# A change to a kernel

A Trainium2 kernel in Tile. Each change is traced through the code before it is run; then its result is given, and at the end why.

## The inputs

From the reference program:

~~~python
kernel_name = 'mk_cond_resid_d1_seqx_r4_586c96'
~~~

The reference program's inputs, by name, type and shape:

~~~text
x: float32 [128, 64, 1024]
cond_512: float32 [128, 128]
L0_cond_weights: float32 [4, 64, 64, 3]
L0_cond_biases: float32 [4, 64]
L0_cond_mod_w: float32 [4, 64, 128]
L0_cond_mod_b: float32 [4, 64]
~~~

## The kernel

This version passes the check below.

~~~python
from contextlib import ExitStack
import concourse.bass as bass
import concourse.tile as tile
from concourse import mybir
from concourse._compat import with_exitstack
F32 = mybir.dt.float32
AF = mybir.ActivationFunctionType
ALU = mybir.AluOpType
PSUM = bass.MemoryType.PSUM
NL = 4
C = 64
K = 3
EPS = 1e-8
SCALE = 1.0 / float((C * K**2) ** 0.5)
BLUR2 = [x / 32.0 for x in (1.0, 6.0, 15.0, 20.0, 15.0, 6.0, 1.0)]
@with_exitstack
def kernel_body(
    ctx: ExitStack,
    tc: tile.TileContext,
    x: bass.AP,
    x_ends: bass.AP,
    params_s: bass.AP,
    params_io: bass.AP,
    params_oi: bass.AP,
    out: bass.AP,
    out_ends: bass.AP,
):
    nc = tc.nc
    NP, P, NXC = x.shape
    B = 2 * NP
    NQ = B // 4
    HB = B // 2
    NT = 9
    T, Bo = slice(0, C), slice(C, P)
    HALF = (T, Bo)
    nc_v, nc_a, nc_g = nc.vector, nc.scalar, nc.gpsimd
    ctx.enter_context(tc.manual_schedule())
    const = ctx.enter_context(tc.tile_pool(name="const", bufs=1))
    setup = ctx.enter_context(tc.tile_pool(name="setup", bufs=2))
    wd_pool = ctx.enter_context(tc.tile_pool(name="wd_pool", bufs=4))
    s_pool = ctx.enter_context(tc.tile_pool(name="s_pool", bufs=4))
    r_pool = ctx.enter_context(tc.tile_pool(name="r_pool", bufs=4))
    wf_pool = ctx.enter_context(tc.tile_pool(name="wf_pool", bufs=3))
    tpool = ctx.enter_context(tc.tile_pool(name="tpool", bufs=4))
    mpool = ctx.enter_context(tc.tile_pool(name="mpool", bufs=2))
    gpool = ctx.enter_context(tc.tile_pool(name="gpool", bufs=2))
    opool = ctx.enter_context(tc.tile_pool(name="opool", bufs=4))
    ps_conv = ctx.enter_context(tc.tile_pool(name="ps_conv", bufs=2, space=PSUM))
    ps_w = ctx.enter_context(tc.tile_pool(name="ps_w", bufs=1, space=PSUM))
    ps_y = ctx.enter_context(tc.tile_pool(name="ps_y", bufs=1, space=PSUM))
    NM = NL * C
    par_s = const.tile([P, NM + B + 2 * NL], F32, name="par_s")
    par_io = const.tile([P, (NL + 1) * K * C], F32, name="par_io")
    par_oi = const.tile([P, NL * K * C + C], F32, name="par_oi")
    nc.sync.dma_start(par_s, params_s)
    nc.scalar.dma_start(par_io[T], params_io)
    nc.sync.dma_start(par_io[Bo], params_io)
    for rows in HALF:
        nc.sync.dma_start(par_oi[rows], params_oi)
    mwT = par_s[:, :NM].rearrange("s (l c) -> s l c", l=NL)
    styT = par_s[:, NM : NM + B]
    mb = par_s[:, NM + B : NM + B + NL]
    bb = par_s[:, NM + B + NL :]
    wio = par_io[:, : NL * K * C].rearrange("i (l k o) -> i l k o", l=NL, k=K)
    w1r = par_io[:, NL * K * C :].rearrange("i (k o) -> i k o", k=K)
    woi = par_oi[:, : NL * K * C].rearrange("o (l k i) -> o l k i", l=NL, k=K)
    idn = par_oi[:, NL * K * C :]
    NX = 4
    PL = NXC // 3
    Xs = [const.tile([P, NXC], F32, name=f"X{i}") for i in range(NX)]
    def load(p, planes=slice(0, 3)):
        if p < NP:
            at = slice(planes.start * PL, planes.stop * PL)
            nc.sync.dma_start(Xs[p % NX][:, at], x[p, :, at])
    one = const.tile([P, 1], F32, name="one")
    eps = const.tile([P, 1], F32, name="eps")
    Z = const.tile([P, 512], F32, name="Z")
    E = const.tile([P, NT, C], F32, name="E")
    w1s = const.tile([P, K + 1, K, C], F32, name="w1s")
    nc_v.memset(one, 1.0)
    nc_v.memset(Z, 0.0)
    nc_v.memset(eps, EPS)
    nc_a.activation(one, one, AF.Sqrt)
    for p in range(NX):
        load(p)
    Xe = const.tile([P, B, 8], F32, name="Xe")
    def unit(pool, name):
        if pool is ps_w:
            return [pool.tile([P, 512], F32, tag=f"u{r}", name=f"{name}_{r}") for r in range(2)]
        t = pool.tile([P, 2, 512], F32, tag="u", name=name)
        return [t[:, r, :] for r in range(2)]
    NB = 170
    Y = ps_y.tile([P, 2, 512], F32, name="Y")
    Y2 = {}
    def y_bank(p, s):
        return Y2[p][s] if p in Y2 else Y[:, s]
    def zeros_to_y(sets, n, p=0):
        for i in range(sets):
            rows = HALF[i % 2]
            for cols in HALF:
                nc.tensor.matmul(
                    y_bank(p, i % 2)[cols, :n], Z[rows, :C], Z[rows, :n], start=True, stop=True
                )
    sc, ssq, var, dm, nw = (
        const.tile([P, NL, B], F32, name=n) for n in ("sc", "ssq", "var", "dm", "nw")
    )
    wsq = const.tile([P, NL, K, C], F32, name="wsq")
    q2 = const.tile([P, NL, C], F32, name="q2")
    mbs = const.tile([P, NL], F32, name="mbs")
    def by_layer(ps, bs):
        n = bs.stop - bs.start
        return ps[:, : NL * n].rearrange("c (l b) -> c l b", l=NL)
    def mod_matmul(bs, ps):
        for l in range(NL):
            for cols in HALF:
                nc.tensor.matmul(
                    by_layer(ps, bs)[cols, l], mwT[:, l], styT[:, bs], start=True, stop=True
                )
    def mod_scale(bs, src, of=None):
        of = of or bs
        m = mbs[:, :, None].to_broadcast([P, NL, bs.stop - bs.start])
        src = by_layer(src, of)[:, :, bs.start - of.start : bs.stop - of.start]
        nc_v.scalar_tensor_tensor(sc[:, :, bs], src, SCALE, m, op0=ALU.mult, op1=ALU.add)
        nc_v.tensor_mul(ssq[:, :, bs], sc[:, :, bs], sc[:, :, bs])
    def var_matmul(bs, ps):
        for l in range(NL):
            for cols in HALF:
                nc.tensor.matmul(
                    by_layer(ps, bs)[cols, l], q2[T, l, :], ssq[T, l, bs], start=True, stop=True
                )
    def var_root(bs, src):
        nc_a.activation(nw[:, :, bs], by_layer(src, bs), AF.Sqrt, bias=eps)
        nc_v.tensor_scalar(var[:, :, bs], by_layer(src, bs), EPS, None, op0=ALU.add)
    def var_inverse(bs, ls=slice(0, NL)):
        nc_v.reciprocal(dm[:, ls, bs], nw[:, ls, bs])
    d2 = const.tile([P, 16], F32, name="d2")
    n2 = const.tile([P, 16], F32, name="n2")
    def newton(v, y, n):
        nc_v.tensor_mul(n, y, v)
        nc_v.scalar_tensor_tensor(n, n, -0.5, y, op0=ALU.mult, op1=ALU.mult)
        nc_v.scalar_tensor_tensor(y, n, 1.5, y, op0=ALU.add, op1=ALU.mult)
    def first_inverse(bs):
        nc_v.reciprocal(d2, nw[:, 2, bs])
        newton(var[:, 2, bs], d2, n2)
    def var_newton(bs, ls=slice(0, NL)):
        newton(var[:, ls, bs], dm[:, ls, bs], nw[:, ls, bs])
    ALT, ODD, DOWN = slice(0, 4, 2), slice(1, 4, 2), (slice(3, 4), slice(1, 2))
    tA, tB, tC, t0, t02, t3 = (
        const.tile([P, NQ, 2], F32, name=n) for n in ("tA", "tB", "tC", "t0", "t02", "t3")
    )
    def table(eng, t, bs, upper, lower, src, mul):
        qs = slice(bs.start // 4, bs.stop // 4)
        for rows, sel in ((T, upper), (Bo, lower)):
            sel = sel if isinstance(sel, tuple) else (sel,)
            n = 2 // len(sel)
            for i, s in enumerate(sel):
                v = src.rearrange("c (q s) -> c q s", s=4)[rows, :, s]
                dst = t[rows, qs, n * i : n * (i + 1)]
                if isinstance(mul, float):
                    eng.tensor_scalar_mul(dst, v, mul)
                else:
                    m = mul.rearrange("c (q s) -> c q s", s=4)[rows, :, s]
                    eng.tensor_mul(dst, v, m)
    def table_A(bs, d):
        table(nc_v, tA, bs, slice(0, 4, 3), slice(1, 3), sc[:, 3, bs], d)
    def table_B(bs):
        table(nc_g, tB, bs, ALT, DOWN, sc[:, 2, bs], sc[:, 1, bs])
    def table_0(bs):
        table(nc_g, t0, bs, ALT, ODD, sc[:, 0, bs], 1.0)
    def table_02(bs):
        table(nc_g, t02, bs, ALT, ODD, sc[:, 0, bs], -2.0)
    def table_C(bs):
        table(nc_g, tC, bs, slice(0, 2), slice(2, 4), dm[:, 1, bs], dm[:, 0, bs])
    def table_3(bs):
        table(nc_g, t3, bs, ALT, ODD, dm[:, 3, bs], var[:, 3, bs])
    def blur_scale():
        for i in range(K + 1):
            nc_a.activation(w1s[:, i], w1r, AF.Copy, scale=BLUR2[i])
    def blur_matmul(ps):
        for b in range(len(BLUR2)):
            w = w1s[:, min(b, len(BLUR2) - 1 - b)]
            for r, rows in enumerate(HALF):
                both = b % 2 == r
                src = w[rows, 0::2] if both else w[rows, 1]
                at = (b if both else b + 1) // 2
                for cols in HALF:
                    nc.tensor.matmul(
                        ps[r][cols, C * at : C * (at + 1 + both)],
                        idn[rows],
                        src,
                        start=(b == 0),
                        stop=(b == len(BLUR2) - 1),
                        skip_group_check=True,
                    )
    def blur_copy(ps, engs):
        for r, (i, j) in enumerate(((0, 5), (5, NT))):
            dst, src = E[:, i:j].rearrange("c e i -> c (e i)"), ps[r][:, : (j - i) * C]
            if engs[r] is nc_a:
                nc_a.copy(dst, src)
            else:
                engs[r].tensor_copy(dst, src)
    w3 = wio[:, 3]
    Wq = {}
    chain = {}
    def scaled_copy(eng, dst, src, f):
        if eng is nc_a:
            nc_a.activation(dst, src, AF.Copy, scale=f)
        else:
            eng.tensor_scalar(dst, src, f, None, op0=ALU.mult)
    def scale3(q, engs=(nc_a, nc_a)):
        wd = []
        for j in range(2):
            t = wd_pool.tile([P, K * C], F32, tag="wd", name=f"wd{q}_{j}")
            scaled_copy(
                engs[j], t, w3.rearrange("c k o -> c (k o)"), tA[:, q, j : j + 1]
            )
            wd.append(t)
        chain[q] = wd
    def stage1(q, pool=None, engs=(nc_a, nc_a), between=None):
        wd = chain[q]
        ps = unit(pool or ps_w, f"psS{q}")
        for k in range(K):
            for r, rows in enumerate(HALF):
                for c, cols in enumerate(HALF):
                    src = wd[c if r == 0 else 1 - c]
                    nc.tensor.matmul(
                        ps[r][cols, k * C : (k + K) * C],
                        woi[rows, 2, k, :],
                        src[rows, :],
                        start=(k == 0),
                        stop=(k == K - 1),
                        skip_group_check=True,
                    )
        if between:
            between()
        st = []
        for r in range(2):
            t = s_pool.tile([P, 5, C], F32, tag="S", name=f"S{q}_{r}")
            scaled_copy(
                engs[r], t.rearrange("c a o -> c (a o)"), ps[r][:, : 5 * C], tB[:, q, r : r + 1]
            )
            st.append(t)
        chain[q] = st
        return ps
    def stage2(q, pool=None, engs=(nc_a, nc_a), between=None):
        st = chain[q]
        ps = unit(pool or ps_w, f"psR{q}")
        for n, e in enumerate((-2, -1, 0, 1, 2, 3, 4, 5, 6)):
            if e % 2 == 0:
                a, lo, m = slice(0, 5, 2), e // 2 + 1, 3
            else:
                a, lo, m = slice(1, 4, 2), (e + 3) // 2, 2
            for r, rows in enumerate(HALF):
                for c, cols in enumerate(HALF):
                    src = st[c if r == 0 else 1 - c]
                    nc.tensor.matmul(
                        ps[r][cols, lo * C : (lo + m) * C],
                        E[rows, e // 2 + 1 + (e % 2) * 5, :],
                        src[rows, a, :],
                        start=(n == 0),
                        stop=(n == 8),
                        skip_group_check=True,
                    )
        if between:
            between()
        rt = []
        for r in range(2):
            t = r_pool.tile([P, 7, C], F32, tag="R", name=f"R{q}_{r}")
            scaled_copy(
                engs[r], t.rearrange("c t o -> c (t o)"), ps[r][:, : 7 * C], tC[:, q, r : r + 1]
            )
            rt.append(t)
        chain[q] = rt
        return ps
    def stage3(q, part, pool=None, engs=(nc_a, nc_a)):
        rt = chain[q]
        ps = unit(pool or ps_w, f"psW{q}_{part}")
        if part == 0:
            Wq[q] = (
                wf_pool.tile([P, 2, NT, C], F32, tag="Wf", name=f"Wf{q}"),
                wf_pool.tile([P, 3, 2, K, C], F32, tag="H", name=f"H{q}"),
            )
        W = Wq[q][0]
        t_lo, t_hi = ((0, 5), (5, 9))[part]
        order = (0, 1, 2) if part == 0 else (2, 1, 0)
        for k in order:
            lo, hi = max(t_lo, k), min(t_hi, 7 + k)
            for r, rows in enumerate(HALF):
                for c, cols in enumerate(HALF):
                    nc.tensor.matmul(
                        ps[r][cols, (lo - t_lo) * C : (hi - t_lo) * C],
                        woi[rows, 0, k, :],
                        rt[c][rows, lo - k : hi - k, :],
                        start=(k == order[0]),
                        stop=(k == order[-1]),
                        skip_group_check=True,
                    )
        for r in range(2):
            one, two = t0[:, q, r : r + 1], t02[:, q, r : r + 1]
            p3 = ps[r][:, : 6 * C].rearrange("c (g t o) -> c g t o", g=2, t=K)
            if part == 0:
                w3_ = W[:, r, :6, :].rearrange("c (g t) o -> c g t o", t=K)
                scaled_copy(engs[r], w3_[:, :, :2], p3[:, :, :2], one)
                scaled_copy(engs[r], W[:, r, 2, :], ps[r][:, 2 * C : 3 * C], two)
            else:
                scaled_copy(engs[r], W[:, r, 5:9:3, :], p3[:, :, 0], two)
                scaled_copy(
                    engs[r],
                    W[:, r, 6:8, :].rearrange("c t o -> c (t o)"),
                    ps[r][:, C : 3 * C],
                    one,
                )
        return ps
    def residual(q):
        W = Wq[q][0]
        for r in range(2):
            v = W[:, r, 4, :]
            nc_v.scalar_tensor_tensor(v, idn, t3[:, q, r : r + 1], v, op0=ALU.mult, op1=ALU.add)
    def combine(q):
        W, H_ = Wq[q]
        chain.pop(q)
        a, b, c = (W[:, :, i::K, :] for i in range(K))
        h1, h2, h3 = (H_[:, i] for i in range(3))
        nc_v.scalar_tensor_tensor(h2, c, -0.5, a, op0=ALU.mult, op1=ALU.add)
        residual(q)
        nc_v.scalar_tensor_tensor(h3, c, -1.5, h2, op0=ALU.mult, op1=ALU.add)
        nc_v.tensor_add(h1, h2, b)
        nc_v.tensor_sub(h2, h2, b)
        nc_v.scalar_tensor_tensor(h3, b, 2.0, h3, op0=ALU.mult, op1=ALU.add)
    NJ = 2 * NB + 2
    HO = 3 * NB
    Ts = {}
    Gs = {}
    part = {}
    SLOT = {0: 0, 4: 1, 1: 2, 2: 3, 3: 4}
    def plane(buf, i, first=0, n=NJ):
        if i == 3:
            i, first = 0, first + 1
        at = PL * (2 - i) + first
        return buf[:, at : at + n]
    def pre1(p, eng=nc_g):
        if p >= NP:
            return
        X = Xs[p % NX]
        Ts[p] = t = tpool.tile([P, 5, PL], F32, tag="T", name=f"T{p}")
        Gs[p] = g = gpool.tile([P, 3 * PL], F32, tag="G", name=f"G{p}")
        nc_v.scalar_tensor_tensor(
            g[:, PL:], X[:, : 2 * PL], 0.5, X[:, PL:], op0=ALU.mult, op1=ALU.subtract
        )
        nc_v.scalar_tensor_tensor(
            plane(g, 2), plane(X, 3), 0.5, plane(X, 2), op0=ALU.mult, op1=ALU.subtract
        )
        load(p + NX, slice(0, 1))
        eng.tensor_add(t[:, 2, :NJ], plane(g, 2), plane(g, 1))
        eng.tensor_sub(t[:, 3, :NJ], plane(g, 2), plane(g, 1))
    def pre2a(p, eng=nc_v):
        if p < NP:
            X, t = Xs[p % NX], Ts[p]
            eng.tensor_sub(t[:, 4, :NJ], plane(X, 3), plane(X, 1))
            load(p + NX, slice(1, 3))
    def pre2b(p):
        if p >= NP:
            return
        t, g = Ts[p], Gs.pop(p)
        a, b = plane(g, 2), plane(g, 0)
        both = lambda v, step: bass.AP(v.tensor, v.offset, [list(v.ap[0]), [step, 2], [1, NJ]])
        nc_v.tensor_sub(t[:, 0:2, :NJ], both(a, PL), both(b, 1))
    def pre2(p):
        pre2a(p)
        pre2b(p)
    def product(p, m, ps):
        W, H_ = Wq[p // 2]
        r0 = p % 2
        for g in range(3):
            for s, rows in enumerate(HALF):
                for h, cols in enumerate(HALF):
                    if m in (0, 4):
                        w = W[rows, r0, K * g + m // 2, :]
                    else:
                        w = H_[rows, m - 1, r0, g, :]
                    j = NB * h + g
                    nc.tensor.matmul(
                        ps[s][cols],
                        w,
                        Ts[p][rows, SLOT[m], j : j + NB],
                        start=(g == 0 and m not in (0, 4)),
                        stop=(g == 2),
                        skip_group_check=True,
                    )
    def m_tile(tag, p, shape=(2, NB)):
        return mpool.tile([P, *shape], F32, tag=tag, name=f"{tag}_{p}")
    def convA12(p):
        if p >= NP:
            return
        ps = ps_conv.tile([P, 2, 512], F32, tag="u", name=f"psA{p}")
        m = [ps[:, :, i * NB : (i + 1) * NB] for i in range(3)]
        product(p, 1, [m[0][:, s] for s in range(2)])
        product(p, 2, [m[1][:, s] for s in range(2)])
        part[p] = m
        if p == NP - 1:
            m1_copy(p)
    def m1_copy(p):
        m1s[p] = m_tile("m1", p)
        nc_a.activation(m1s[p], part[p][0], AF.Copy, scale=-1.0)
    m1s = {}
    def convA3(p):
        if p >= NP:
            return
        m = part[p]
        product(p, 3, [m[2][:, s] for s in range(2)])
        if p not in m1s:
            m1_copy(p)
        m1 = m1s.pop(p)
        m3 = m_tile("m3", p, (2, 2, NB))
        nc_a.activation(m3[:, :, 0, :], m[2], AF.Copy, scale=1.0 / 6.0)
        nc_a.activation(m3[:, :, 1, :], m[2], AF.Copy, scale=4.0 / 6.0)
        part[p] = (m1, m[1], m3)
    def seed1(p):
        if p >= NP:
            return
        m1, m2, m3 = part.pop(p)
        u, v = m_tile("u", p), m_tile("v", p)
        nc_v.scalar_tensor_tensor(u, m2, -1.0 / 3.0, m1, op0=ALU.mult, op1=ALU.add)
        nc_v.scalar_tensor_tensor(v, m2, 1.0 / 3.0, m1, op0=ALU.mult, op1=ALU.add)
        part[p] = m3, u, v
    def seed2(p):
        if p >= NP:
            return
        m3, u, v = part.pop(p)
        uu = u[:, :, None, :].to_broadcast([P, 2, 2, NB])
        blocks = lambda y: y[..., : 2 * NB].rearrange("c s (i j) -> c s i j", i=2)
        y1 = slice(2 * NB, 3 * NB)
        if p in Y2:
            ys = [(y_bank(p, s)[:, None, :], slice(s, s + 1)) for s in range(2)]
        else:
            ys = [(Y, slice(0, 2))]
        for y, k in ys:
            nc_v.tensor_add(blocks(y), uu[:, k], m3[:, k])
        for y, k in ys:
            nc_v.scalar_tensor_tensor(
                y[..., y1], m3[:, k, 0, :], 2.0, v[:, k], op0=ALU.mult, op1=ALU.add
            )
    def seed(p):
        seed1(p)
        seed2(p)
    os = {}
    def convB(p, between=None):
        product(p, 0, [y_bank(p, s)[:, :NB] for s in range(2)])
        if between:
            between()
        product(p, 4, [y_bank(p, s)[:, NB : 2 * NB] for s in range(2)])
        Ts.pop(p)
        os[p] = opool.tile([P, 2, HO], F32, tag="o", name=f"o{p}")
    def output(p, s, eng=nc_a, parts=((0, 3),)):
        b = 2 * p + s
        d3, add = dm[:, 3, b : b + 1], oc[:, b : b + 1]
        for i, j in parts:
            dst = os[p][:, s, i * NB : j * NB]
            src = y_bank(p, s)[:, i * NB : j * NB]
            if eng is nc_a:
                nc_a.activation(dst, src, AF.Identity, bias=add, scale=d3)
            else:
                eng.tensor_scalar(dst, src, d3, add, op0=ALU.mult, op1=ALU.add)
    def store(p, s):
        nc.sync.dma_start(out[p, :, s], os[p][:, s])
    raw = [const.tile([P, 2, 512], F32, name=f"raw{i}") for i in range(2)]
    turn = [0]
    def slot(matmuls, *ns):
        ps = unit(ps_w, "psE")
        matmuls(ps)
        turn[0] ^= 1
        r = raw[turn[0]]
        for i, n in enumerate(ns):
            nc_a.copy(r[:, i, :n], ps[i][:, :n])
    def last(i, n, j):
        return raw[turn[0]][:, i, : n * j].rearrange("c (b j) -> c b j", j=j)
    a1, b1s, c0f, c2f, Da, oc = (
        const.tile([P, B], F32, name=n) for n in ("a1", "b1s", "c0f", "c2f", "Da", "oc")
    )
    wsum = const.tile([P, 3, C], F32, name="wsum")
    cc = [const.tile([P, B], F32, name=f"cc{l}") for l in range(2)]
    def weight_sums():
        for i, w in enumerate((woi[:, 1], wio[:, 2], wio[:, 3])):
            nc_g.tensor_add(wsum[:, i, :], w[:, 0, :], w[:, 1, :])
            nc_g.tensor_add(wsum[:, i, :], wsum[:, i, :], w[:, 2, :])
    def vector_a1(bs):
        nc_g.tensor_mul(a1[:, bs], sc[:, 2, bs], sc[:, 1, bs])
    def vector_Da(bs):
        nc_g.tensor_mul(Da[:, bs], sc[:, 3, bs], dm[:, 2, bs])
    def with_bias(dst, v, l, bs):
        n = bs.stop - bs.start
        nc_g.tensor_mul(dst[:, bs], v[:, bs], bb[:, l : l + 1].to_broadcast([P, n]))
    def vector_c0(bs):
        with_bias(c0f, dm[:, 1], 0, bs)
    def vector_b1(bs):
        with_bias(b1s, sc[:, 2], 1, bs)
    def vector_c2(bs):
        with_bias(c2f, sc[:, 3], 2, bs)
    def const_matmul(l, bs, ps):
        src = c0f if l == 0 else cc[l - 1]
        for cols in HALF:
            nc.tensor.matmul(
                ps[cols, : bs.stop - bs.start], wsum[T, l, :], src[T, bs], start=True, stop=True
            )
    def const_of(l, bs):
        n = bs.stop - bs.start
        at = 2 * NB + 4 + l * n
        return Y[:, 0, at : at + n]
    def const_first(l, bs):
        src = c0f if l == 0 else cc[l - 1]
        for cols in HALF:
            nc.tensor.matmul(
                const_of(l, bs)[cols],
                wsum[T, l, :],
                src[T, bs],
                start=False,
                stop=True,
                skip_group_check=True,
            )
    def const_rest(l, bs, src):
        src = src[:, : bs.stop - bs.start]
        if l == 2:
            nc_v.tensor_mul(oc[:, bs], src, dm[:, 3, bs])
            nc_v.tensor_scalar(oc[:, bs], oc[:, bs], bb[:, 3:4], None, op0=ALU.add)
        else:
            add, f = ((b1s, 2.0), (c2f, 1.0))[l]
            nc_v.tensor_mul(cc[l][:, bs], src, (a1, Da)[l][:, bs])
            nc_v.scalar_tensor_tensor(
                cc[l][:, bs], add[:, bs], f, cc[l][:, bs], op0=ALU.mult, op1=ALU.add
            )
    Xm = const.tile([P, B, 8], F32, name="Xm")
    Xs0 = [Xm[:, :HB], Xm[:, HB:]]
    a0, c0, a2, c2 = (const.tile([P, HB], F32, name=n) for n in ("a0", "c0", "a2", "c2"))
    g1 = const.tile([P, 6, C], F32, name="g1")
    g3 = const.tile([P, 6, C], F32, name="g3")
    Ye = [const.tile([P, HB, 8], F32, name=f"Ye{s}") for s in range(2)]
    Ue = [const.tile([P, HB, 11], F32, name=f"Ue{s}") for s in range(2)]
    Ve = [const.tile([P, HB, 12], F32, name=f"Ve{s}") for s in range(2)]
    Oe = const.tile([P, B, 3], F32, name="Oe")
    def zeros():
        for t in Ye:
            nc_g.memset(t[:, :, 0:1], 0.0)
            nc_g.memset(t[:, :, 7:8], 0.0)
        for t in Ue:
            nc_g.memset(t[:, :, 0:1], 0.0)
            nc_g.memset(t[:, :, 10:11], 0.0)
        for t in Ve:
            nc_g.memset(t[:, :, 0:2], 0.0)
            nc_g.memset(t[:, :, 10:12], 0.0)
        nc_g.memset(g1, 0.0)
        nc_g.memset(g3, 0.0)
    def spread(t, n):
        return t[:, :, None].to_broadcast([P, t.shape[1], n])
    def blurred(g, src, k1, k3, part):
        for b, f in list(enumerate((k1, k3, k3, k1)))[2 * part : 2 * part + 2]:
            dst = g[:, b : b + K, :]
            nc_v.scalar_tensor_tensor(dst, src, f, dst, op0=ALU.mult, op1=ALU.add)
    def setup_x(h):
        bs = slice(h * HB, (h + 1) * HB)
        nc_v.tensor_tensor(Xm[:, bs], Xe[:, bs], spread(sc[:, 0, bs], 8), op=ALU.mult)
    def setup0():
        for rows, bs in ((T, slice(0, HB)), (Bo, slice(HB, B))):
            nc_v.tensor_mul(a0[rows], dm[rows, 1, bs], dm[rows, 0, bs])
            nc_v.tensor_copy(c0[rows], c0f[rows, bs])
    def setup1(part):
        blurred(g1, woi[:, 1], 0.25, 0.75, part)
    def setup2(part):
        blurred(g3, wio[:, 3], 0.125, 0.375, part)
    def setup3():
        for rows, bs in ((T, slice(0, HB)), (Bo, slice(HB, B))):
            nc_v.tensor_copy(a2[rows], Da[rows, bs])
            nc_v.tensor_copy(c2[rows], c2f[rows, bs])
    def ends_matmul(ps, n, taps, weight, moving):
        for i in range(taps):
            for r, rows in enumerate(HALF):
                for c, cols in enumerate(HALF):
                    nc.tensor.matmul(
                        ps[r][cols, : HB * n].rearrange("c (b j) -> c b j", j=n),
                        weight(i, r, c)[rows],
                        moving(i, r, c)[rows],
                        start=(i == 0),
                        stop=(i == taps - 1),
                    )
    def ends0(ps):
        ends_matmul(
            ps, 6, K, lambda i, r, c: wio[:, 0, i, :], lambda i, r, c: Xs0[c][:, :, i : i + 6]
        )
    def scaled(dst, s, n, a, c):
        nc_v.tensor_tensor(dst, last(s, HB, n), spread(a, n), op=ALU.mult)
        nc_v.tensor_tensor(dst, dst, spread(c, n), op=ALU.add)
    def rest0(s):
        scaled(Ye[s][:, :, 1:7], s, 6, a0, c0)
    def ends1(part):
        n = 5 - part
        def weight(i, r, c):
            return g1[:, 2 * i + (part if c == 0 else 1 - part), :]
        def moving(i, r, c):
            col = 2 - i + (c + part if c else 0)
            return Ye[c][:, :, col : col + n]
        return lambda ps: ends_matmul(ps, n, K, weight, moving)
    def rest1(part):
        n = 5 - part
        for h in range(2):
            bs = slice(h * HB, (h + 1) * HB)
            dst = Ue[h][:, :, 1 + part : 10 : 2]
            nc_v.tensor_tensor(dst, last(h, HB, n), spread(a1[:, bs], n), op=ALU.mult)
    def rest1_bias(h):
        bs = slice(h * HB, (h + 1) * HB)
        dst = Ue[h][:, :, 1:10]
        nc_v.scalar_tensor_tensor(
            dst, spread(b1s[:, bs], 9), 2.0, dst, op0=ALU.mult, op1=ALU.add
        )
        for rows, col in ((T, 1), (Bo, 9)):
            dst = Ue[h][rows, :, col]
            nc_v.scalar_tensor_tensor(
                dst, b1s[rows, bs], -0.25, dst, op0=ALU.mult, op1=ALU.add
            )
    def ends2(ps):
        ends_matmul(
            ps,
            8,
            K,
            lambda i, r, c: wio[:, 2, i, :],
            lambda i, r, c: Ue[c][:, :, i + r : i + r + 8],
        )
    def rest2(s):
        scaled(Ve[s][:, :, 2:10], s, 8, a2, c2)
    def ends3(ps):
        ends_matmul(
            ps,
            3,
            6,
            lambda i, r, c: g3[:, i, :],
            lambda i, r, c: Ve[c][:, :, i + 2 * c : i + 2 * c + 5 : 2],
        )
    def rest3():
        for h in range(2):
            bs = slice(h * HB, (h + 1) * HB)
            nc_v.tensor_tensor(Oe[:, bs], last(h, HB, 3), spread(dm[:, 3, bs], 3), op=ALU.mult)
    def rest3_bias():
        for rows, xs in ((T, slice(1, 4)), (Bo, slice(4, 7))):
            nc_v.scalar_tensor_tensor(
                Oe[rows], Oe[rows], bb[rows, 3:4], Xe[rows, :, xs], op0=ALU.add, op1=ALU.add
            )
        nc.sync.dma_start(out_ends, Oe.rearrange("c b j -> c (b j)"))
    PART = slice(0, 16), slice(16, 32), slice(32, B)
    pm = [unit(ps_conv, f"psM{i}") for i in range(2)]
    BOTH = nc_a, nc_v
    LATER = slice(PART[0].stop, B)
    Y2["fill"] = unit(ps_w, "psF")
    n_later = NL * (B - PART[0].stop)
    zeros_to_y(2, 512)
    nc_v.tensor_scalar_mul(mbs, mb, SCALE)
    mod_matmul(PART[0], pm[0][0])
    nc_a.activation(wsq[T, :2], wio[T, :2], AF.Square)
    nc_v.tensor_mul(wsq[T, 2:], wio[T, 2:], wio[T, 2:])
    blur_scale()
    zeros_to_y(4, 256)
    mod_scale(PART[0], pm[0][0])
    nc_v.tensor_add(q2[T], wsq[T, :, 0, :], wsq[T, :, 1, :])
    nc_v.tensor_add(q2[T], q2[T], wsq[T, :, 2, :])
    for table_of in (table_B, table_0, table_02):
        table_of(PART[0])
    var_matmul(PART[0], pm[0][1])
    var_root(PART[0], pm[0][1])
    psB = [Y[:, r] for r in range(2)]
    blur_matmul(psB)
    mod_matmul(LATER, pm[1][0])
    zeros_to_y(2, 256, "fill")
    weight_sums()
    first_inverse(PART[0])
    table_A(PART[0], d2)
    scale3(0, BOTH)
    blur_copy(psB, BOTH)
    stage1(0, None, BOTH)
    scale3(1)
    nc_a.copy(raw[0][:, 0, :n_later], pm[1][0][:, :n_later])
    var_inverse(PART[0])
    var_newton(PART[0])
    for of in (table_C, vector_c0, table_3, vector_a1, vector_Da, vector_b1, vector_c2):
        of(PART[0])
    scale3(2)
    zeros_to_y(2, 256)
    pre1(0, nc_v)
    mod_scale(PART[1], raw[0][:, 0], LATER)
    for of in (table_B, vector_a1, table_0, table_02, vector_b1, vector_c2):
        of(PART[1])
    stage2(0, None, BOTH)
    pre2a(0)
    zeros_to_y(2, 512)
    const_first(0, PART[0])
    const_rest(0, PART[0], const_of(0, PART[0]))
    stage3(0, 0, None, BOTH)
    var_matmul(PART[1], pm[1][1])
    stage1(1, ps_conv)
    const_first(1, PART[0])
    const_rest(1, PART[0], const_of(1, PART[0]))
    var_root(PART[1], pm[1][1])
    pre2b(0)
    stage3(0, 1, None, BOTH)
    stage1(2, ps_conv)
    const_first(2, PART[0])
    combine(0)
    const_rest(2, PART[0], const_of(2, PART[0]))
    stage2(1, ps_conv)
    convA12(0)
    convA3(0)
    pre1(1, nc_v)
    pre2a(1)
    stage3(1, 0)
    scale3(3)
    seed(0)
    pre1(2)
    convA12(1)
    stage3(1, 1)
    convA3(1)
    combine(1)
    pre2a(2)
    seed1(1)
    pre2b(1)
    pre1(3)
    REST = PART[2]
    n, n1 = (bs.stop - bs.start for bs in (REST, PART[1]))
    def var_and_constant(ps):
        var_matmul(REST, ps[0])
        const_matmul(0, PART[1], ps[1])
    SLOTS = {
        1: (var_and_constant, NL * n, n1),
        2: (lambda ps: const_matmul(1, PART[1], ps[0]), n1),
        3: (lambda ps: const_matmul(2, PART[1], ps[0]), n1),
        5: (lambda ps: const_matmul(0, REST, ps[0]), n),
        6: (lambda ps: const_matmul(1, REST, ps[0]), n),
        7: (lambda ps: const_matmul(2, REST, ps[0]), n),
        9: (ends0, HB * 6, HB * 6),
        12: (ends1(0), HB * 5, HB * 5),
        14: (ends1(1), HB * 4, HB * 4),
        19: (ends2, HB * 8, HB * 8),
        24: (ends3, HB * 3, HB * 3),
    }
    def after(side):
        return raw[turn[0]][:, side, :]
    def layers(i, j):
        return REST, slice(i, j)
    EXTRA = {
        (0, 1): lambda: mod_scale(REST, raw[0][:, 0], LATER),
        (1, 0): lambda: (table_B(REST), vector_a1(REST)),
        (1, 1): lambda: (var_root(REST, after(0)), const_rest(0, PART[1], after(1))),
        (2, 0): lambda: (var_inverse(*layers(2, 3)), table_0(REST), vector_b1(REST)),
        (2, 1): lambda: (const_rest(1, PART[1], after(0)), var_newton(*layers(2, 3))),
        (3, 0): lambda: (table_A(REST, dm[:, 2, REST]), table_02(REST), vector_c2(REST)),
        (3, 1): lambda: (const_rest(2, PART[1], after(0)), var_inverse(*layers(1, 2))),
        (4, 0): lambda: (var_inverse(*layers(0, 1)), vector_Da(REST)),
        (4, 1): lambda: (var_newton(*layers(0, 2)), table_C(REST), vector_c0(REST)),
        (5, 0): lambda: var_inverse(*layers(3, 4)),
        (5, 1): lambda: (
            const_rest(0, REST, after(0)),
            var_newton(*layers(3, 4)),
            table_3(REST),
        ),
        (6, 0): lambda: setup_x(0),
        (6, 1): lambda: const_rest(1, REST, after(0)),
        (7, 0): lambda: setup_x(1),
        (7, 1): lambda: const_rest(2, REST, after(0)),
        (8, 0): setup0,
        (9, 0): setup3,
        (9, 1): lambda: rest0(0),
        (10, 0): lambda: rest0(1),
        (10, 1): lambda: setup1(0),
        (11, 0): lambda: setup1(1),
        (12, 1): lambda: rest1(0),
        (14, 1): lambda: rest1(1),
        (15, 0): lambda: rest1_bias(0),
        (16, 0): lambda: rest1_bias(1),
        (17, 0): lambda: setup2(0),
        (17, 1): lambda: setup2(1),
        (19, 1): lambda: rest2(0),
        (20, 0): lambda: rest2(1),
        (24, 1): rest3,
        (25, 0): rest3_bias,
    }
    for q in range(NQ):
        p = 2 * q
        c, s = q + 2, q + 3
        if q == 1:
            nc.sync.dma_start(Xe, x_ends)
            zeros()
        if c < NQ:
            stage2(c)
        convB(p)
        output(p, 0)
        if c < NQ:
            stage3(c, 0)
        if q == NQ - 1:
            seed2(p + 1)
        output(p, 1, nc_a if q < NQ - 1 else nc_v)
        if q == NQ - 1:
            store(p, 0)
            store(p, 1)
            convB(p + 1)
            for i in (2, 0, 1):
                for r, eng in enumerate(BOTH):
                    output(p + 1, r, eng, ((i, i + 1),))
            for i in range(2):
                store(p + 1, i)
            break
        convA12(p + 2)
        if q:
            if q < NQ - 2:
                pre2(p + 3)
            store(p, 0)
            pre1(p + 4)
            store(p, 1)
            seed(p + 1)
            if q == NQ - 2:
                pre2(p + 3)
        else:
            store(p, 0)
            store(p, 1)
            seed2(p + 1)
            var_inverse(PART[1])
            var_newton(PART[1])
            table_A(PART[1], dm[:, 2, PART[1]])
            for of in (table_C, vector_c0, table_3, vector_Da):
                of(PART[1])
            pre2(p + 3)
            pre2b(p + 2)
            pre1(p + 4)
        EXTRA.get((q, 0), lambda: None)()
        if c < NQ:
            stage3(c, 1)
        convA3(p + 2)
        if q == NQ - 2:
            convA12(p + 3)
            convA3(p + 3)
        side = SLOTS.get(q)
        convB(p + 1, (lambda: slot(*side)) if side else None)
        if q == NQ - 2:
            seed(p + 2)
            seed1(p + 3)
        output(p + 1, 0)
        output(p + 1, 1, nc_a if q < NQ - 2 else nc_v)
        if c == NQ - 1:
            banks = unit(ps_w, "Y2")
            Y2[p + 2] = Y2[p + 4] = banks
            zeros_to_y(2, 2 * NB, p + 2)
        pre2(p + 4)
        store(p + 1, 0)
        pre1(p + 5)
        store(p + 1, 1)
        if q < NQ - 2:
            seed(p + 2)
        if s < NQ:
            stage1(s)
        if s + 1 < NQ:
            scale3(s + 1)
        if c < NQ:
                combine(c)
        EXTRA.get((q, 1), lambda: None)()
        if q < NQ - 2:
            convA12(p + 3)
            convA3(p + 3)
def kernel(x, cond_512, L0_cond_weights, L0_cond_biases, L0_cond_mod_w, L0_cond_mod_b):
    import numpy as np
    import concourse.bacc as bacc
    from concourse.bass_utils import run_bass_kernel_spmd
    x, cond, wts, bs, mw, mb = (
        np.asarray(a)
        for a in (x, cond_512, L0_cond_weights, L0_cond_biases, L0_cond_mod_w, L0_cond_mod_b)
    )
    B, _, L = x.shape
    zero = np.zeros_like(x[:, :, :1])
    ends = np.stack(
        [np.concatenate(e, 2) for e in ((zero, x[:, :, :7]), (x[:, :, L - 7 :], zero))]
    )
    NBL = 170
    PL = 2 * NBL + 4
    pad = np.pad(x, ((0, 0), (0, 0), (1, 3 * PL - 1 - L)))
    planes = pad.reshape(B, C, PL, 3).transpose(0, 1, 3, 2)[:, :, ::-1]
    twice = lambda a: np.concatenate([a, a], 0)
    flat = lambda a: a.reshape(C, -1)
    mod = mw.transpose(2, 0, 1)
    ins = {
        "x": planes.reshape(B // 2, 2 * C, 3 * PL),
        "x_ends": ends.transpose(0, 2, 1, 3).reshape(2 * C, -1, 8),
        "params_s": np.concatenate(
            [
                mod.reshape(mod.shape[0], -1),
                cond.T,
                twice(mb.T),
                twice(bs.T),
            ],
            1,
        ),
        "params_io": np.concatenate(
            [
                flat(wts.transpose(2, 0, 3, 1)),
                flat(wts[1].transpose(1, 2, 0)[:, ::-1]),
            ],
            1,
        ),
        "params_oi": np.concatenate(
            [flat(wts.transpose(1, 0, 3, 2)), np.eye(C, dtype=np.float32)], 1
        ),
    }
    nc = bacc.Bacc("TRN2", target_bir_lowering=False, num_devices=1)
    arrays, args = {}, []
    for name, a in ins.items():
        a = np.ascontiguousarray(a)
        arrays[f"in_{name}"] = a
        args.append(
            nc.dram_tensor(f"in_{name}", a.shape, mybir.dt.from_np(a.dtype), kind="ExternalInput").ap()
        )
    for i, shape in enumerate(([B // 2, 2 * C, 2, 3 * NBL], [2 * C, B * 3])):
        args.append(nc.dram_tensor(f"out_{i}", shape, F32, kind="ExternalOutput").ap())
    with tile.TileContext(nc) as tc:
        kernel_body(tc, *args)
    r = run_bass_kernel_spmd(nc, [arrays], core_ids=[0])
    rows, sides = (np.asarray(r.results[0][f"out_{i}"]) for i in range(2))
    rows = rows.reshape(B // 2, 2, C, 2, 3, NBL)[:, :, :, :, [0, 2, 1]]
    rows = rows.transpose(0, 3, 2, 1, 5, 4).reshape(B, C, 6 * NBL)
    sides = sides.reshape(2, C, B, 3).transpose(0, 2, 1, 3)
    return np.concatenate([sides[0], rows[:, :, : L - 6], sides[1]], 2)
~~~

## The check

Each version is built for the chip and then run in the instruction-level simulator with its race detector on. The run must end, and the outputs must be finite and agree with the reference within bounds. A version can fail by a data race, a semaphore race, a deadlock, NaN or inf, wrong values, a read of memory that it has not written, or a refusal by the build. The simulator fills memory that was never written with NaN and refuses most reads of bytes that still belong to an earlier tile. Tile gives a tile its slot at its first write; tiles of one tag take their slots in the order in which the code first writes them, while other ready work may be reordered; a deadlock over slots is found when the kernel is built. The race detector takes semaphore waits and drains, with what follows from them, as order. Queue order serves between TensorE's matmuls and transposes, except in the row-tile case below; on another engine it does not order a compute instruction's write after an earlier compute instruction's read, whatever the distance. It also counts as data races, when nothing orders them, two engines on one PSUM bank and 32-partition quadrant, reads included; two matmuls from different row tiles of one tiling mode into one bank and quadrant; and two Pool instructions in which different Q7 cores both read or both write the same 16 partitions, the cores being counted from each operand's start partition. A wait on an engine's compute instruction covers its earlier compute instructions. Most reads of SBUF or PSUM bytes last written under another tensor's name are refused, padding included.

## Change 1, to the kernel above

~~~diff
--- before.py
+++ after.py
@@ -351,8 +351,12 @@
             plane(g, 2), plane(X, 3), 0.5, plane(X, 2), op0=ALU.mult, op1=ALU.subtract
         )
         load(p + NX, slice(0, 1))
-        eng.tensor_add(t[:, 2, :NJ], plane(g, 2), plane(g, 1))
-        eng.tensor_sub(t[:, 3, :NJ], plane(g, 2), plane(g, 1))
+        def rest(eng):
+            eng.tensor_add(t[:, 2, :NJ], plane(g, 2), plane(g, 1))
+            eng.tensor_sub(t[:, 3, :NJ], plane(g, 2), plane(g, 1))
+        if eng is None:
+            return rest
+        rest(eng)
     def pre2a(p, eng=nc_v):
         if p < NP:
             X, t = Xs[p % NX], Ts[p]
@@ -397,49 +401,39 @@
         product(p, 1, [m[0][:, s] for s in range(2)])
         product(p, 2, [m[1][:, s] for s in range(2)])
         part[p] = m
-        if p == NP - 1:
-            m1_copy(p)
+        m1_copy(p)
     def m1_copy(p):
-        m1s[p] = m_tile("m1", p)
-        nc_a.activation(m1s[p], part[p][0], AF.Copy, scale=-1.0)
-    m1s = {}
+        m = part[p]
+        m1 = m_tile("m1", p)
+        nc_a.activation(m1, m[0], AF.Copy, scale=-1.0)
+        part[p] = (m1, *m[1:])
     def convA3(p):
-        if p >= NP:
-            return
-        m = part[p]
-        product(p, 3, [m[2][:, s] for s in range(2)])
-        if p not in m1s:
-            m1_copy(p)
-        m1 = m1s.pop(p)
-        m3 = m_tile("m3", p, (2, 2, NB))
-        nc_a.activation(m3[:, :, 0, :], m[2], AF.Copy, scale=1.0 / 6.0)
-        nc_a.activation(m3[:, :, 1, :], m[2], AF.Copy, scale=4.0 / 6.0)
-        part[p] = (m1, m[1], m3)
+        if p < NP:
+            m3 = part[p][2]
+            product(p, 3, [m3[:, s] for s in range(2)])
+    y1s = {}
+    def sum_of(out, x, f, y):
+        nc_v.scalar_tensor_tensor(out, x, f, y, op0=ALU.mult, op1=ALU.add)
     def seed1(p):
         if p >= NP:
             return
         m1, m2, m3 = part.pop(p)
         u, v = m_tile("u", p), m_tile("v", p)
-        nc_v.scalar_tensor_tensor(u, m2, -1.0 / 3.0, m1, op0=ALU.mult, op1=ALU.add)
-        nc_v.scalar_tensor_tensor(v, m2, 1.0 / 3.0, m1, op0=ALU.mult, op1=ALU.add)
-        part[p] = m3, u, v
+        y1s[p] = mpool.tile([P, 2, NB], F32, tag="y1", name=f"y1_{p}", bufs=3)
+        sum_of(u, m2, -1.0 / 3.0, m1)
+        sum_of(v, m2, 1.0 / 3.0, m1)
+        sum_of(y1s[p], m3, 2.0 / 6.0, v)
+        part[p] = m3, u
     def seed2(p):
         if p >= NP:
             return
-        m3, u, v = part.pop(p)
-        uu = u[:, :, None, :].to_broadcast([P, 2, 2, NB])
-        blocks = lambda y: y[..., : 2 * NB].rearrange("c s (i j) -> c s i j", i=2)
-        y1 = slice(2 * NB, 3 * NB)
-        if p in Y2:
-            ys = [(y_bank(p, s)[:, None, :], slice(s, s + 1)) for s in range(2)]
-        else:
-            ys = [(Y, slice(0, 2))]
-        for y, k in ys:
-            nc_v.tensor_add(blocks(y), uu[:, k], m3[:, k])
-        for y, k in ys:
-            nc_v.scalar_tensor_tensor(
-                y[..., y1], m3[:, k, 0, :], 2.0, v[:, k], op0=ALU.mult, op1=ALU.add
-            )
+        m3, u = part.pop(p)
+        banks = [(slice(s, s + 1), y_bank(p, s)[:, None]) for s in range(2)]
+        if p not in Y2:
+            banks = [(slice(0, 2), Y)]
+        for i, f in enumerate((1.0 / 6.0, 4.0 / 6.0)):
+            for k, y in banks:
+                sum_of(y[..., i * NB : (i + 1) * NB], m3[:, k], f, u[:, k])
     def seed(p):
         seed1(p)
         seed2(p)
@@ -451,12 +445,12 @@
         product(p, 4, [y_bank(p, s)[:, NB : 2 * NB] for s in range(2)])
         Ts.pop(p)
         os[p] = opool.tile([P, 2, HO], F32, tag="o", name=f"o{p}")
-    def output(p, s, eng=nc_a, parts=((0, 3),)):
+    def output(p, s, eng=nc_a, parts=((0, 2), (2, 3))):
         b = 2 * p + s
         d3, add = dm[:, 3, b : b + 1], oc[:, b : b + 1]
         for i, j in parts:
             dst = os[p][:, s, i * NB : j * NB]
-            src = y_bank(p, s)[:, i * NB : j * NB]
+            src = y1s[p][:, s] if i == 2 else y_bank(p, s)[:, i * NB : j * NB]
             if eng is nc_a:
                 nc_a.activation(dst, src, AF.Identity, bias=add, scale=d3)
             else:
@@ -647,7 +641,6 @@
     pm = [unit(ps_conv, f"psM{i}") for i in range(2)]
     BOTH = nc_a, nc_v
     LATER = slice(PART[0].stop, B)
-    Y2["fill"] = unit(ps_w, "psF")
     n_later = NL * (B - PART[0].stop)
     zeros_to_y(2, 512)
     nc_v.tensor_scalar_mul(mbs, mb, SCALE)
@@ -665,22 +658,20 @@
     var_root(PART[0], pm[0][1])
     psB = [Y[:, r] for r in range(2)]
     blur_matmul(psB)
-    mod_matmul(LATER, pm[1][0])
-    zeros_to_y(2, 256, "fill")
     weight_sums()
     first_inverse(PART[0])
     table_A(PART[0], d2)
     scale3(0, BOTH)
     blur_copy(psB, BOTH)
-    stage1(0, None, BOTH)
-    scale3(1)
-    nc_a.copy(raw[0][:, 0, :n_later], pm[1][0][:, :n_later])
     var_inverse(PART[0])
     var_newton(PART[0])
     for of in (table_C, vector_c0, table_3, vector_a1, vector_Da, vector_b1, vector_c2):
         of(PART[0])
+    stage1(0, None, BOTH)
+    mod_matmul(LATER, pm[1][0])
+    scale3(1)
+    nc_a.copy(raw[0][:, 0, :n_later], pm[1][0][:, :n_later])
     scale3(2)
-    zeros_to_y(2, 256)
     pre1(0, nc_v)
     mod_scale(PART[1], raw[0][:, 0], LATER)
     for of in (table_B, vector_a1, table_0, table_02, vector_b1, vector_c2):
@@ -690,6 +681,7 @@
     zeros_to_y(2, 512)
     const_first(0, PART[0])
     const_rest(0, PART[0], const_of(0, PART[0]))
+    rest_of_1 = pre1(1, None)
     stage3(0, 0, None, BOTH)
     var_matmul(PART[1], pm[1][1])
     stage1(1, ps_conv)
@@ -697,6 +689,7 @@
     const_rest(1, PART[0], const_of(1, PART[0]))
     var_root(PART[1], pm[1][1])
     pre2b(0)
+    rest_of_1(nc_v)
     stage3(0, 1, None, BOTH)
     stage1(2, ps_conv)
     const_first(2, PART[0])
@@ -705,28 +698,33 @@
     stage2(1, ps_conv)
     convA12(0)
     convA3(0)
-    pre1(1, nc_v)
     pre2a(1)
+    pre1(2)
     stage3(1, 0)
     scale3(3)
     seed(0)
-    pre1(2)
+    pre2b(1)
     convA12(1)
     stage3(1, 1)
     convA3(1)
     combine(1)
     pre2a(2)
+    pre1(3)
     seed1(1)
-    pre2b(1)
-    pre1(3)
+    pre2b(2)
+    var_inverse(PART[1])
+    var_newton(PART[1])
+    table_A(PART[1], dm[:, 2, PART[1]])
+    for of in (table_C, vector_c0, table_3, vector_Da):
+        of(PART[1])
     REST = PART[2]
     n, n1 = (bs.stop - bs.start for bs in (REST, PART[1]))
     def var_and_constant(ps):
         var_matmul(REST, ps[0])
-        const_matmul(0, PART[1], ps[1])
+        const_matmul(1, PART[1], ps[1])
     SLOTS = {
-        1: (var_and_constant, NL * n, n1),
-        2: (lambda ps: const_matmul(1, PART[1], ps[0]), n1),
+        1: (lambda ps: const_matmul(0, PART[1], ps[0]), n1),
+        2: (var_and_constant, NL * n, n1),
         3: (lambda ps: const_matmul(2, PART[1], ps[0]), n1),
         5: (lambda ps: const_matmul(0, REST, ps[0]), n),
         6: (lambda ps: const_matmul(1, REST, ps[0]), n),
@@ -742,22 +740,24 @@
     def layers(i, j):
         return REST, slice(i, j)
     EXTRA = {
-        (0, 1): lambda: mod_scale(REST, raw[0][:, 0], LATER),
-        (1, 0): lambda: (table_B(REST), vector_a1(REST)),
-        (1, 1): lambda: (var_root(REST, after(0)), const_rest(0, PART[1], after(1))),
-        (2, 0): lambda: (var_inverse(*layers(2, 3)), table_0(REST), vector_b1(REST)),
-        (2, 1): lambda: (const_rest(1, PART[1], after(0)), var_newton(*layers(2, 3))),
-        (3, 0): lambda: (table_A(REST, dm[:, 2, REST]), table_02(REST), vector_c2(REST)),
-        (3, 1): lambda: (const_rest(2, PART[1], after(0)), var_inverse(*layers(1, 2))),
-        (4, 0): lambda: (var_inverse(*layers(0, 1)), vector_Da(REST)),
-        (4, 1): lambda: (var_newton(*layers(0, 2)), table_C(REST), vector_c0(REST)),
-        (5, 0): lambda: var_inverse(*layers(3, 4)),
-        (5, 1): lambda: (
-            const_rest(0, REST, after(0)),
-            var_newton(*layers(3, 4)),
-            table_3(REST),
+        (1, 1): lambda: (
+            mod_scale(REST, raw[0][:, 0], LATER),
+            const_rest(0, PART[1], after(0)),
         ),
-        (6, 0): lambda: setup_x(0),
+        (2, 0): lambda: (table_B(REST), vector_a1(REST)),
+        (2, 1): lambda: (var_root(REST, after(0)), const_rest(1, PART[1], after(1))),
+        (3, 0): lambda: (var_inverse(*layers(2, 3)), table_0(REST), vector_b1(REST)),
+        (3, 1): lambda: (const_rest(2, PART[1], after(0)), var_newton(*layers(2, 3))),
+        (4, 0): lambda: (
+            table_A(REST, dm[:, 2, REST]),
+            var_inverse(*layers(1, 2)),
+            table_02(REST),
+            vector_c2(REST),
+        ),
+        (4, 1): lambda: (var_inverse(*layers(0, 1)), vector_Da(REST)),
+        (5, 0): lambda: (var_newton(*layers(0, 2)), table_C(REST), vector_c0(REST)),
+        (5, 1): lambda: (const_rest(0, REST, after(0)), var_inverse(*layers(3, 4))),
+        (6, 0): lambda: (var_newton(*layers(3, 4)), table_3(REST), setup_x(0)),
         (6, 1): lambda: const_rest(1, REST, after(0)),
         (7, 0): lambda: setup_x(1),
         (7, 1): lambda: const_rest(2, REST, after(0)),
@@ -817,14 +817,8 @@
             store(p, 0)
             store(p, 1)
             seed2(p + 1)
-            var_inverse(PART[1])
-            var_newton(PART[1])
-            table_A(PART[1], dm[:, 2, PART[1]])
-            for of in (table_C, vector_c0, table_3, vector_Da):
-                of(PART[1])
             pre2(p + 3)
-            pre2b(p + 2)
-            pre1(p + 4)
+            pre1(p + 4, nc_v)
         EXTRA.get((q, 0), lambda: None)()
         if c < NQ:
             stage3(c, 1)
@@ -843,10 +837,11 @@
             banks = unit(ps_w, "Y2")
             Y2[p + 2] = Y2[p + 4] = banks
             zeros_to_y(2, 2 * NB, p + 2)
-        pre2(p + 4)
-        store(p + 1, 0)
-        pre1(p + 5)
-        store(p + 1, 1)
+        if q:
+            pre2(p + 4)
+            store(p + 1, 0)
+            pre1(p + 5)
+            store(p + 1, 1)
         if q < NQ - 2:
             seed(p + 2)
         if s < NQ:
@@ -855,6 +850,11 @@
             scale3(s + 1)
         if c < NQ:
                 combine(c)
+        if q == 0:
+            store(p + 1, 0)
+            store(p + 1, 1)
+            pre2(p + 4)
+            pre1(p + 5, nc_v)
         EXTRA.get((q, 1), lambda: None)()
         if q < NQ - 2:
             convA12(p + 3)
~~~

### Trace

Step 1. Hunks in order.
- `pre1`: with `eng` None it returns a closure `rest` that writes T slots 2 and 3.
- `convA12`/`m1_copy`/`convA3`: the m1 copy always follows product 2; the SBUF tile m3 goes away and m3 stays in PSUM.
- `seed1`/`seed2`: new SBUF tag `y1` (bufs=3); Y columns 340:510 are no longer seeded.
- `output`: two parts, part 2 read from `y1s`.
- Prologue: fill banks and two zero passes removed; `var_inverse`/tables of PART[0] before `stage1(0)`; `mod_matmul(LATER)` after it; `pre1(1)`, `pre1(2)`, `pre2b(1)`, `pre2b(2)` and the PART[1] tables earlier.
- `SLOTS`/`EXTRA`: the REST chain shifts by about one trip.
- Loop q=0: stores before `pre2(4)`, `pre1(5, nc_v)`; `pre2b(2)` removed.

Step 2. Values of the new seed. Old blocks: u + m3/6, u + 4·m3/6, and 2·(m3/6) + v. New: `sum_of(y[..., i * NB : (i + 1) * NB], m3[:, k], f, u[:, k])` with f = 1/6, 4/6, and `sum_of(y1s[p], m3, 2.0 / 6.0, v)`. The three agree. `convB` adds only into `[:NB]` and `[NB : 2 * NB]`, so block 2 never needed accumulation and may live in SBUF.

Step 3. Operand legality. Each `sum_of` has one PSUM tensor (m2 or m3) and one SBUF tensor (m1, v or u). The Trainium skill's PSUM page says a second PSUM input would read as zeros; there is none here. Shapes: m3 is [128,2,170]; for Y2 banks `y_bank(p, s)[:, None]` is [128,1,512], cut to [128,1,170] against `m3[:, k]` with k one wide. They match. The `bufs=3` argument of `mpool.tile` is the builder's to accept; no printed line shows it, though the slot count per tag is a pool notion.

Step 4. Are the has_written bits still set under `convB`, which starts with no start flag? The removed zero passes were `"fill"` and one of width 256. The kept `zeros_to_y(2, 512)` follows the blur and sets all 512 columns in both banks and both column halves. `const_first` lands at columns 344 to 391 with start=False, and no later start=True touches Y. For Y2, `zeros_to_y(2, 2 * NB, p + 2)` covers 340 columns, exactly what `convB` adds to. The bits are set.

Step 5. m3 in PSUM holds its `ps_conv` slot (two slots) until `seed2`. Does the code order ever ask for a slot too soon? psA0 takes the slot of `stage1(2)`, psA1 that of `stage2(1)`; `seed(0)` precedes `convA12(1)`. At q=0, `convA12(2)` needs psA0, freed by `seed(0)`. `seed2(1)` then frees psA1, and `convA12(3)` at the trip's end takes it. At q=1, `convA12(4)` needs psA2, freed by `seed(2)` in trip 0; `seed(3)` precedes `convA12(5)`. At q=NQ-2, `seed(p + 1)` precedes `convA12(p + 3)`. In the last trip `seed2(p + 1)` reads a tile that nothing replaces. No cycle.

Step 6. SBUF tags. m1 (2): at q=NQ-2 m1 of p+2 and p+3 are live, and p+1 was read by `seed(p + 1)` in between. u (2): at most p+2 and p+3. y1 (3): at q=NQ-2, `seed(p + 2)` and `seed1(p + 3)` come before `output(p + 1, ...)`, so p+1, p+2, p+3 are live together; p+3 takes the slot of p, whose outputs came earlier in that trip. Three slots are exactly enough. Space: m3 gave 2·2720 bytes, y1 takes 3·1360, so the pool shrinks.

Step 7. G (2 slots) and T (4). G0 at `pre1(0)`, G1 at `pre1(1, None)`; `pre2b(0)` frees G0, then `rest_of_1` reads G1. `pre1(2)` takes G0's slot; `pre2b(1)` frees G1 before `pre1(3)`. `pre2b(2)` frees G2, so `pre1(4, nc_v)` at q=0 has a slot, and `pre2(3)` frees G3 for `pre1(5, nc_v)`. T4 comes after `convB(0)`, T5 after `convB(1)`. T1's first write is in `rest_of_1`, after T0's and before T2's. Everything fits.

Step 8. Are T and X bytes written before use? `convA12(1)` reads T1 slots 2 and 3 from `rest_of_1`; `convA3(1)` reads slot 4 from `pre2a(1)`; `convB(1)` reads 0 and 1 from `pre2b(1)`. For p=2 all three calls are in the prologue; p=3 gets `pre2(3)` at q=0; p=4 gets `pre2(4)` at the end of q=0, before `convA12(4)`. The closure reads only g, so `load(5, slice(0, 1))` issued before it overwrites nothing it needs.

Step 9. `raw[0]` holds the LATER product. Does a slot overwrite it before `mod_scale(REST, ...)`, now at (1,1)? `turn` starts at 0; the q=1 slot flips it to 1 and fills `raw[1]`. The q=2 slot writes `raw[0]`, after (1,1) in code. So `after(0)` at (1,1) is `raw[1]`, holding `const_matmul(0, PART[1])`. At q=2 `var_and_constant` needs ssq of REST and cc[0], both from (1,1). At (2,1) `after(0)` and `after(1)` match their widths 384 and 16. At q=3 the third constant uses cc[1] from (2,1).

Step 10. Are REST tables in time (first q of REST is 8)? tA: layer 2 inverse (3,0), Newton (3,1), table (4,0); `scale3(8)` is at the end of q=4, before (4,1). tB (2,0) against `stage1(8)` in q=5. tC: inverses (4,0) and (4,1), Newton and table (5,0), before `stage2(8)` at q=6. t0 (3,0), t02 (4,0). t3: inverse (5,1), Newton and table (6,0), before `combine(8)` late in q=6. c0f at (5,0) precedes the q=5 slot; c2f (4,0) and Da (4,1) precede (6,1). oc of REST at (7,1) precedes q=8. t3 is in the same trip but earlier.

Step 11. PART[1] tables in the prologue need `var_root(PART[1], ...)` and `mod_scale(PART[1], ...)`, both earlier. `scale3(4)` at q=0 finds tA. PART[0]: `table_C` still precedes `stage2(0)`.

Step 12. Bank conflicts. `product(p, 3, ...)` writes the bank that `m1_copy` reads; the old code did this for p = NP-1, and Tile orders same-bank pairs of two engines within a tensor. Start flags of product 3 clear bits, not the finished data of m2. Row tiles: T rows go to bank 0 and Bo rows to bank 1 in products, zeros and stages. The q=2 slot puts T rows into `ps[1]`, but the ACT copy separates that tile from the next in the slot.

Step 13. The moved stores at q=0 wait for `output(1, ...)`, issued before; the SP queue then continues with loads, and nothing earlier needs those loads. No hang.

Step 14. No fault was found. The riskiest new access is DVE's late read of m3 from PSUM in `seed2`; the order `seed2(p + 1)` before `convA12(p + 3)` closes it. Remaining doubt lies in the builder's acceptance of `bufs=3` and in Pool ordering of the moved tables. The forecast is a pass.

Verdict before the run: it passes the check (chance of passing: 87 in 100).

### Result

The version passed the check. It also gave the right result on a Trainium2 chip.

## Why change 1 passed

A near version deadlocked:

~~~text
DeadlockException: Deadlock detected!
Tile y1_63_9607 (needed by I-9610, InstTensorScalarPtr from kernel.py::416) is waiting for a slot of tag 'y1' of pool 'mpool' (bufs=2); all of that tag's slots are held by y1_61_9511, y1_62_9597.
If the tiles on a line above must be live at the same time, raise bufs= for their tag or give some of them another tag.
  line 915, in kernel: with tile.TileContext(nc) as tc:
~~~

From that version to this one:

~~~diff
--- before.py
+++ after.py
@@ -420,5 +420,5 @@
         m1, m2, m3 = part.pop(p)
         u, v = m_tile("u", p), m_tile("v", p)
-        y1s[p] = m_tile("y1", p)
+        y1s[p] = mpool.tile([P, 2, NB], F32, tag="y1", name=f"y1_{p}", bufs=3)
         sum_of(u, m2, -1.0 / 3.0, m1)
         sum_of(v, m2, 1.0 / 3.0, m1)
~~~

The closest call is the new `y1` tag, because the third output block now sits in SBUF from `seed1` until `output` reads it. The message's tiles 61, 62 and 63 belong to the trip `q == NQ - 2`, where p = 60. There `seed(p + 1)` writes y1_61, then `seed(p + 2)` and `seed1(p + 3)` write y1_62 and y1_63. Only after that come `output(p + 1, 0)` and `output(p + 1, 1, nc_a if q < NQ - 2 else nc_v)`, the last reads of y1_61.

So three tiles are live at once. With `m_tile("y1", p)` the pool's two slots were held by y1_61 and y1_62. I-9610, the first write of y1_63, could not start. The message names the tile, the tag and the holders. The rest of the cycle follows from the code: the second read of y1_61 is a VectorE instruction written after I-9610, so it likely stood behind it.

`bufs=3` gives y1_63 the slot of y1_60, which `output(p, 0)` and `output(p, 1, ...)` have read earlier in that trip. The rule is from the code and the message: a tag needs as many slots as tiles live at the next first write, the new tile included, where the read that would free a slot is held behind that write. The near version was stopped by the build, so no program existed to run.

The trace in hindsight. Step 6 decided it: it counted p+1, p+2 and p+3 live together, gave p+3 the slot of p and found three slots "exactly enough", which the near version's message confirms. Its bytes recount: 2·2720 = 5440 given up against 3·1360 = 4080 taken. Step 14 named the late read of m3 as the riskiest access, but the near version broke on `y1`. The pass settles step 3's doubt that `tile` accepts `bufs=3`, and, in the simulator, step 14's doubt about Pool ordering of the moved tables; the chip run gave the right result.

To carry over. When a change keeps a value in a rotating tile from one stage to a later one, count the tiles of that tag live in the irregular last trips as well as the steady ones, and check whether the read that frees a slot is written after the write that needs it.
